# A change to a kernel

A Trainium2 kernel in raw Bass. Each change is traced through the code before it is run; then its result is given, and at the end why.

## The inputs

From the reference program:

~~~python
kernel_name = 'mk_vit_tower_cls_d1_tok_img768_r4_34ed23'
~~~

The reference program's inputs, by name, type and shape:

~~~text
x: float32 [16, 128, 128, 3]
cls_tok: float32 [1, 1, 192]
L0_tok_W: float32 [768, 192]
L0_tok_b: float32 [192]
L0_attn_Wq: float32 [12, 192, 16]
L0_attn_Wk: float32 [12, 192, 16]
L0_attn_Wv: float32 [12, 192, 16]
L0_attn_bq: float32 [12, 16]
L0_attn_bk: float32 [12, 16]
L0_attn_bv: float32 [12, 16]
L0_attn_Wo: float32 [192, 192]
L0_attn_bo: float32 [192]
L0_ffn_slot_params: float32 [192, 8, 4]
L0_ffn_scale: float32 []
L0_ffn_W_down: float32 [8, 192, 24]
L0_ffn_b_down: float32 [8, 24]
L0_ffn_W_up: float32 [8, 24, 192]
L0_ffn_b_up: float32 [8, 192]
~~~

## The kernel

This version passes the check below. Parts that the changes do not touch are left out, as marked.

~~~python
from contextlib import ExitStack
import concourse.bass as bass
from concourse import mybir
F32 = mybir.dt.float32
BF16 = mybir.dt.bfloat16
ALU = mybir.AluOpType
ACT = mybir.ActivationFunctionType
AX = mybir.AxisListType
B, NPATCH, D, PIX = 16, 64, 192, 768
HEADS, HD = 12, 16
TOK = NPATCH + 1
EXPERTS, SLOTS, HID = 8, 4, 24
NS = EXPERTS * SLOTS
PAIRS = B // 2
KC = 2
DC = D // KC
PC = PIX // 128
HC = HEADS // KC
HP = HEADS // 2
HPC = HP // KC
VW = 2 * HD + 2
QW = 32
NG = EXPERTS // 4
GROUPS = B // 4
EARLY_IMAGES = B - 4
ACT_HEADS = 3
SM_SCALE = HD ** -0.5
LN_EPS = 1e-5
L2_EPS = 1e-6
MASKED = -1e30
FIELDS_A = [("cls", D), ("btok", D), ("bq", KC), ("bk", KC), ("scale", 1)]
FIELDS_B = [("wq", KC * D), ("wk", KC * D), ("wv", KC * D)]
FIELDS_D = [("bo", D), ("bv", D)]
FIELDS_C = [("wo", KC * D), ("slots", KC * NS), ("wdown", KC * EXPERTS * QW), ("wup", NG * D), ("bdown", NG), ("bup", D)]
def width(fields):
    return sum(n for _, n in fields)
def offsets(fields):
    at, out = 0, {}
    for name, n in fields:
        out[name] = (at, n)
        at += n
    return out
def vit_tower_kernel(nc, xt, wtok, pack_a, pack_b, pack_d, pack_c, out_tok, out_cls):
    with ExitStack() as ctx:
        def sb(name, shape, dt=F32):
            return ctx.enter_context(nc.sbuf_tensor(name, shape, dt))
        def sem(name):
            return ctx.enter_context(nc.semaphore(name))
# ... lines 49 to 62 left out
        def field(name):
            for tile, fields in ((pa, FIELDS_A), (pb, FIELDS_B), (pc, FIELDS_C), (pd, FIELDS_D)):
                if name in offsets(fields):
                    a, n = offsets(fields)[name]
                    return tile[:, a:a + n]
# ... lines 68 to 117 left out
        disp = sb("disp", [64, 129])
        disp_t = sb("disp_t", [128, 64])
        disp_cls = sb("disp_cls", [64, 64])
        h_all = sb("h_all", [128, PAIRS, D])
# ... lines 122 to 148 left out
        bank = [ctx.enter_context(nc.psum_tensor(f"bank{i}", [128, 512], F32)) for i in (4, 5, 6, 7)]
        s_ps = ctx.enter_context(nc.psum_tensor("s_ps", [128, KC, 512], F32))
        pt_ps = ctx.enter_context(nc.psum_tensor("pt_ps", [128, 2, 512], F32))
        qx_ps, kl_ps, vm_ps, o_ps = bank
        cls_ps = pt_ps[:, 0, :]
        cls_end_ps = s_ps[:, 1, :]
# ... lines 155 to 165 left out
        (tok_done, ln1t_done, qk_done, v_done, s_done, pta_done, ptb_done, pv_done, ot_done, wo_done, xnt_done,
         ll_done, dc_done, xx_done) = (sem(n) for n in (
             "tok_done", "ln1t_done", "qk_done", "v_done", "s_done", "pta_done", "ptb_done", "pv_done", "ot_done",
             "wo_done", "xnt_done", "ll_done", "dc_done", "xx_done"))
        (h_ready, hbo_ready, ln1_step, ln1t_ready, q_ready, k_ready, km_act_ready, km_dve_ready, v_ready, smax_ready, ssub_ready,
         probs_ready, pta_ready, ptb_ready, pinv_ready, ctx_ready, ctxt_ready, h1_ready, ln2_step, xnt_ready,
         cmax_ready, cexp_ready, cinv_ready, comb_ready, dmax_ready, dexp_ready, dinv_ready, disp_ready,
         dcls_ready, dispt_ready, combt_ready, slots_ready) = (sem(n) for n in (
             "h_ready", "hbo_ready", "ln1_step", "ln1t_ready", "q_ready", "k_ready", "km_act_ready", "km_dve_ready",
             "v_ready",
             "smax_ready", "ssub_ready", "probs_ready", "pta_ready", "ptb_ready", "pinv_ready", "ctx_ready",
             "ctxt_ready", "h1_ready", "ln2_step", "xnt_ready", "cmax_ready", "cexp_ready", "cinv_ready",
             "comb_ready", "dmax_ready", "dexp_ready", "dinv_ready", "disp_ready", "dcls_ready", "dispt_ready",
             "combt_ready", "slots_ready"))
        passed = sem("passed")
        hid_done, hid_ready, ys_done, ys_ready, y_done, y_ready, yc_done, yc_ready, out_sp, out_act = (sem(n) for n in (
            "hid_done", "hid_ready", "ys_done", "ys_ready", "y_done", "y_ready", "yc_done", "yc_ready",
            "out_sp", "out_act"))
        SLOT_STEPS = 10
        WAIT_INPUTS, WAIT_NORM1, WAIT_COPY, WAIT_NORM2, WAIT_SOFTMAX, WAIT_ROUTING = (
            15, 8, 6, 13, 8, 20)
        IDENT, POWERS, HEAD_MASK, CAUSAL, CLS_HEADS, SLOT_MASK, CONSTANTS = 2, 5, 8, 12, 15, 18, 23
# ... lines 188 to 191 left out
        CLS = {name: i + 1 for i, name in enumerate(names)}
        def has(eng, s, n):
            if not isinstance(n, int) or n > 0:
                eng.wait_ge(s, n)
        def settled(eng):
            eng.sem_inc(passed, 1)
        def capped(n):
            return min(n, PAIRS) if isinstance(n, int) else n
        def all_slots(eng, run):
            def peeled(first, end):
                for t in range(first, end):
                    run(t, lambda k: 0 <= t + k < PAIRS)
            peeled(1, 2)
            with eng.Fori(2, PAIRS - 2) as t:
                run(t, lambda k: True)
            peeled(PAIRS - 2, PAIRS - 1)
        EARLY_CHUNKS = 4
        PC_PARTS = [slice(0, PC // 2), slice(PC // 2, PC)]
# ... lines 210 to 227 left out
        def _(pool):
            made = [0]
            def then(instruction):
                made[0] += 1
                instruction.then_inc(const_a, 1)
                pool.wait_ge(const_a, made[0])
            def keep(tile, compare, fill, base, pattern, channel):
                then(pool.affine_select(out=tile, in_=tile, compare_op=compare, fill=fill, base=base,
                                        pattern=pattern, channel_multiplier=channel))
# ... lines 237 to 252 left out
            def late_masks():
                then(pool.memset(slot_mask[:, :], 0.0))
                for b in range(2):
                    then(pool.memset(slot_mask[NS * b:NS * b + NS, 64 * (1 - b):64 * (1 - b) + 64], MASKED))
                then(pool.memset(cls_row_mask[:, :, :], 1.0))
                for b in range(4):
                    keep(cls_row_mask[NS * b:NS * b + NS], ALU.is_equal, 0.0, -b, [[-4, GROUPS], [1, B]], 0)
                assert made[0] == CONSTANTS
            def power(dst, src, exponents, step, n):
                pool.wait_ge(step, n)
                pool.tensor_tensor(dst, src, exponents, ALU.pow).then_inc(step, 1)
            def norm1_power(p):
                power(ln1_rstd[:, 1:2], ln1_rstd[:, 0:1], powers[:, 0:1], ln1_step, LN1_STEPS * p + 3)
            def residual(p):
                pool.wait_ge(h_ready, p + 1)
                pool.tensor_tensor(h_all[:, p, :], h_tok[:, :], b_o, ALU.add).then_inc(hbo_ready, 1)
            def norm2_powers(p):
                power(ln2_s[:, 2:4], ln2_s[:, 0:2], powers[:, 1:3], ln2_step, LN2_STEPS * p + 3)
            def cls_share(p):
                pool.wait_ge(disp_ready, p + 1)
                has(pool, xx_done, p)
                settled(pool)
                pool.tensor_scalar(disp_cls[:, :], ident[0:64, 0:64], disp[:, 128:129], None,
                                   ALU.mult).then_inc(dcls_ready, 1)
            def slot(t, there):
                norm2_powers(t - 1)
                if there(2):
                    norm1_power(t + 2)
                    residual(t + 2)
                cls_share(t - 1)
# ... lines 283 to 299 left out
        def _(pe):
            mm, tr = pe.matmul, pe.transpose
            def two_transposes(dst, src, rows):
                for kc in range(KC):
                    last = tr(dst[0:DC, kc * rows:(kc + 1) * rows], src[0:rows, kc * DC:(kc + 1) * DC],
                              ident[0:rows, 0:rows])
                return last
            def two_chunks(dst, lhs, rhs, first=True):
                for kc in range(KC):
                    last = mm(dst, lhs(kc), rhs(kc), start=first and kc == 0, stop=kc == KC - 1)
                return last
            def keep_clock(n, bank):
                for _ in range(n):
                    mm(bank[:, 0:2 * 128], idle[:, 0:128], idle[:, :], start=True, stop=True)
            def cls_part(result):
# ... lines 315 to 329 left out
                if result == "xn_turned":
                    pe.wait_ge(cls_step, CLS["xn"])
                    pe.wait_ge(q_ready, 2)
                    two_transposes(qx_ps, cls_xn, 64).then_inc(cls_step, 1)
                if result == "logits":
                    two_chunks(cls_end_ps[0:64, 0:NS], lambda k: cls_xn_t[:, k, :], lambda k: slot_dirs[:, k, 0, :])\
# ... lines 336 to 340 left out
            def queries_and_keys(p, early):
                if early:
                    pe.wait_ge(ln1t_ready, p + 1)
                    has(pe, combt_ready, p - 2)
                    has(pe, ctxt_ready, p - 1)
                for m in range(KC):
                    q_rhs = lambda k: ln1_t[:, k, :, 1:TOK]
                    k_rhs = lambda k: ln1_t[:, k, :, :]
                    two_chunks(qx_ps[0:DC, m * 128:(m + 1) * 128], lambda k: w_q[:, k, m * DC:(m + 1) * DC], q_rhs)
                    last = two_chunks(kl_ps[0:DC, m * 2 * TOK:(m + 1) * 2 * TOK],
                                      lambda k: w_k[:, k, m * DC:(m + 1) * DC], k_rhs)
                last.then_inc(qk_done, 1)
            def embedding(p, bank, first=False, chunks=range(PC)):
                if chunks.start == 0:
                    if not first:
                        pe.wait_ge(in_next, 16 * p)
                    has(pe, slots_ready, p - 3)
                    has(pe, v_ready, p - 1)
                x = xt_first if first else xt_next
                for c in chunks:
                    for i, part in enumerate(PC_PARTS):
                        if first and c == part.start:
                            pe.wait_ge(in_wt[i], 16)
                            pe.wait_ge(in_first[i], 16)
# ... lines 365 to 367 left out
            def values(p):
                has(pe, h_ready, capped(p + 2))
                two_chunks(vm_ps[0:64, 0:D], lambda k: ln1_t[:, k, 0, 1:TOK], lambda k: w_v[:, k, :])
                two_chunks(vm_ps[64:128, 0:D], lambda k: ln1_t[:, k, 1, 1:TOK], lambda k: w_v[:, k, :])\
                    .then_inc(v_done, 1)
            def scores(p, m, early):
                if m == 0:
                    if early and p == 0:
                        pe.wait_ge(const_a, CAUSAL)
                    pe.wait_ge(km_act_ready, p + 1)
# ... lines 378 to 387 left out
            def turn_probs(p):
                for m, turned in enumerate((pta_done, ptb_done)):
                    pe.wait_ge(probs_ready, KC * p + m + 1)
                    for i in range(HPC):
                        h = m * HC + 2 * i
                        last = tr(pt_ps[:, m, i * 128:(i + 1) * 128],
                                  probs[:, h:h + 2, :].rearrange("p h j -> p (h j)"), ident[:, :])
                    if m == KC - 1:
                        last = tr(pt_ps[0:HEADS, m, HPC * 128:(HPC + 1) * 128], probs_cls[:, :], ident[:, :])
                    last.then_inc(turned, 1)
            def context(p, early):
                pe.wait_ge(ptb_ready, p + 1)
                if early:
                    has(pe, h1_ready, p)
                    pe.wait_ge(v_ready, p + 1)
                if early and p == 0:
                    pe.wait_ge(cls_values, 1)
                mm(o_ps[:, 0:HP * VW], probs_cls_t[:, :], cls_v_heads[:, :, :].rearrange("h p w -> h (p w)"),
# ... lines 406 to 412 left out
            def turn_context(p, bank):
                pe.wait_ge(ctx_ready, p + 1)
                two_transposes(bank, ctx_n, 128).then_inc(ot_done, 1)
            def turn_norm1(p):
                pe.wait_ge(ln1_step, LN1_STEPS * (p + 1))
                has(pe, ctx_ready, p - 1)
                two_transposes(o_ps, ln1, 128).then_inc(ln1t_done, 1)
            def projection(p, early):
                has(pe, ln1t_ready, capped(p + 3))
                if early:
                    pe.wait_ge(ctxt_ready, p + 1)
                two_chunks(o_ps[:, 0:D], lambda k: ctx_t[:, k, :], lambda k: w_o[:, k, :]).then_inc(wo_done, 1)
            def turn_norm2(p, tokens, bank):
                pe.wait_ge(ln2_step, LN2_STEPS * (p + 1))
                has(pe, q_ready, capped(p + 3))
                two_transposes(bank, tokens, 128).then_inc(xnt_done, 1)
            def logits(p, early):
                pe.wait_ge(xnt_ready, p + 1)
                if early:
                    has(pe, k_ready, capped(p + 3))
                if early and p == 0:
                    pe.wait_ge(cls_xn_col, 1)
                    pe.wait_ge(const_a, SLOT_MASK)
                    pe.wait_ge(slot_step, SLOT_STEPS)
                two_chunks(kl_ps[:, 0:NS], lambda k: xn_t[:, k, 0:128], lambda k: slot_dirs[:, k, 0, :])
                mm(kl_ps[0:64, 64:64 + 129], ident_b[0:64, 0:64], slot_mask[:, :], start=True, stop=False)
                two_chunks(kl_ps[0:64, 64:64 + 129],
                           lambda k: slot_dirs[:, k, :, :].rearrange("p b s -> p (b s)"),
                           lambda k: xn_t[:, k, :], first=False).then_inc(ll_done, 1)
            def turn_weights(p):
                pe.wait_ge(disp_ready, p + 1)
                settled(pe)
                tr(qx_ps[:, 128:256], comb[:, :, :, :].rearrange("p c b s -> p (c b s)"), ident[:, :])
                tr(qx_ps[:, 0:64], disp[:, 0:128], ident[0:64, 0:64]).then_inc(dc_done, 1)
            def slot_inputs(p, tokens):
                pe.wait_ge(dispt_ready, p + 1)
                pe.wait_ge(dcls_ready, p + 1)
                has(pe, v_ready, capped(p + 3))
                for kc in range(KC):
                    mm(vm_ps[0:DC, kc * 64:(kc + 1) * 64], tokens[:, kc * DC:(kc + 1) * DC], disp_t[:, :],
                       start=True, stop=False)
                    last = mm(vm_ps[0:DC, kc * 64:(kc + 1) * 64], cls_xn[:, kc * DC:(kc + 1) * DC],
                              disp_cls[:, :], start=False, stop=True)
                last.then_inc(xx_done, 1)
            def slot(t, there):
                early = isinstance(t, int)
                if early and t == 1:
                    pe.wait_ge(cls_xn_col, 1)
                if there(1):
                    queries_and_keys(t + 1, early)
                if there(2):
                    embedding(t + 2, vm_ps)
                else:
                    pe.wait_ge(slots_ready, PAIRS - 3)
                    pe.wait_ge(v_ready, PAIRS - 1)
                    keep_clock(WAIT_NORM2, vm_ps)
                turn_norm2(t - 1, xn, qx_ps)
                turn_probs(t)
                logits(t - 1, early)
                context(t, early)
                values(t + 1)
                scores(t + 1, 0, early)
                turn_weights(t - 1)
                turn_context(t, kl_ps)
                if there(2):
                    turn_norm1(t + 2)
                scores(t + 1, 1, early)
                slot_inputs(t - 1, xn)
                projection(t, early)
            def hidden_units(images):
                for n in range(EXPERTS):
                    g, j = divmod(n, 4)
                    at = g * 64 + images.start * SLOTS
                    last = two_chunks(hid_ps[32 * j:32 * j + 32, at:at + len(images) * SLOTS],
                                      lambda k: w_down[:, k, n, :],
                                      lambda k: slots_t[:, k, images.start:images.stop, n * SLOTS:(n + 1) * SLOTS])
                last.then_inc(hid_done, 1)
            def slot_outputs(c):
                for g in range(NG):
                    if c == GROUPS - 1:
                        pe.wait_ge(hid_ready, EXPERTS + 4 * (g + 1))
                    last = mm(ys_bank[c][:, 0:D],
                              hidden[:, g, 4 * c:4 * c + 4, :, :].rearrange("p b e s -> p (b e s)"),
                              w_up[:, g, :], start=g == 0, stop=g == NG - 1)
                last.then_inc(ys_done, 1)
            def token_outputs(p):
                pe.wait_ge(combt_ready, p + 1)
                if p == 0:
                    pe.wait_ge(h1_ready, PAIRS)
                pe.wait_ge(ys_ready, max(p // 2 + 1, min(p + 1, len(y_bank))))
                has(pe, y_ready, p + 1 - len(y_bank))
                half = slice(64 * (p % 2), 64 * (p % 2) + 64)
                mm(y_bank[p % 3][:, 0:D], comb_t[half, p, :], y_slots[half, p // 2, :], start=True, stop=True)\
                    .then_inc(y_done, 1)
            def cls_outputs(c):
                pe.wait_ge(ys_ready, c + 1)
                last = mm(yc_ps[0:B, 0:D], cls_comb_t[:, c, :], y_slots[:, c, :], start=c == 0, stop=c == GROUPS - 1)
                if c == GROUPS - 1:
                    last.then_inc(yc_done, 1)
            pe.wait_ge(idle_ready, 1)
            keep_clock(WAIT_INPUTS, vm_ps)
            embedding(0, tok_first_ps, True)
            embedding(1, tok_second_ps)
            keep_clock(WAIT_NORM1, qx_ps)
            pe.wait_ge(const_a, IDENT)
            turn_norm1(0)
            cls_part("ln_turned")
            keep_clock(WAIT_COPY, qx_ps)
            pe.wait_ge(cls_step, CLS["ln_t"])
            pe.wait_ge(in_b, 16)
            queries_and_keys(0, True)
            turn_norm1(1)
            values(0)
            cls_part("v_ps")
            pe.wait_ge(q_ready, 1)
            pe.wait_ge(k_ready, 1)
            queries_and_keys(1, True)
            cls_part("v_turned")
            scores(0, 0, True)
            scores(0, 1, True)
            cls_part("wo_ps")
            embedding(2, vm_ps, chunks=range(0, EARLY_CHUNKS))
            pe.wait_ge(cls_bo, 1)
            turn_probs(0)
            embedding(2, vm_ps, chunks=range(EARLY_CHUNKS, PC))
            context(0, True)
            values(1)
            scores(1, 0, True)
            turn_context(0, kl_ps)
            cls_part("xn_turned")
            turn_norm1(2)
            scores(1, 1, True)
            projection(0, True)
            all_slots(pe, slot)
            pe.wait_ge(ssub_ready, KC * PAIRS)
            pe.wait_ge(slots_ready, EARLY_IMAGES // 2)
            hidden_units(range(0, EARLY_IMAGES))
            cls_part("logits")
            turn_probs(PAIRS - 1)
            pe.wait_ge(v_ready, PAIRS)
            keep_clock(WAIT_SOFTMAX, vm_ps)
            context(PAIRS - 1, True)
            turn_norm2(PAIRS - 2, xn, qx_ps)
            turn_context(PAIRS - 1, last_context_ps)
            logits(PAIRS - 2, True)
            cls_part("comb_turned")
            projection(PAIRS - 1, True)
            keep_clock(WAIT_ROUTING, vm_ps)
            turn_weights(PAIRS - 2)
            turn_norm2(PAIRS - 1, xn_last, last_norm2_ps)
            pe.wait_ge(cls_step, CLS["comb_t"])
            pe.wait_ge(hid_ready, EXPERTS)
            slot_outputs(0)
            logits(PAIRS - 1, True)
            slot_inputs(PAIRS - 2, xn)
            slot_outputs(1)
            slot_outputs(2)
            turn_weights(PAIRS - 1)
            token_outputs(0)
            keep_clock(WAIT_COPY, kl_ps)
            slot_inputs(PAIRS - 1, xn_last)
            token_outputs(1)
            keep_clock(WAIT_COPY, kl_ps)
            pe.wait_ge(slots_ready, PAIRS)
            hidden_units(range(EARLY_IMAGES, B))
            for p in range(2, EARLY_IMAGES // 2):
                token_outputs(p)
            cls_outputs(0)
            slot_outputs(GROUPS - 1)
            cls_outputs(1)
            cls_outputs(2)
            token_outputs(PAIRS - 2)
            token_outputs(PAIRS - 1)
            cls_outputs(GROUPS - 1)
        @block.vector
        def _(dve):
            dve.memset(table[:, :], 0.0)
            dve.memset(idle[:, :], 0.0).then_inc(idle_ready, 1)
            dve.memset(v_pairs[:, :, :, :], 0.0).then_inc(slot_step, 1)
            dve.memset(comb[:, :, :, :], 0.0).then_inc(slot_step, 1)
            dve.memset(hidden[:, :, :, :, :], 0.0).then_inc(hidden_zero, 1)
            dve.wait_ge(slot_step, 2)
            dve.memset(v_pairs[0:64, :, :, 2 * HD:2 * HD + 1], 1.0).then_inc(slot_step, 1)
            dve.memset(v_pairs[64:128, :, :, 2 * HD + 1:VW], 1.0).then_inc(slot_step, 1)
            def cls_statistics():
                dve.bn_stats(c_bn[:, :], cls_in[0:64]).then_inc(cls_step, 1)
                dve.wait_ge(cls_step, CLS["stats"])
                dve.bn_aggr(c_mv[:, :], c_bn[:, :]).then_inc(cls_step, 1)
                dve.wait_ge(cls_step, CLS["mean"])
                dve.tensor_scalar(c_rstd[:, 0:1], c_mv[:, 1:2], LN_EPS, None, ALU.add).then_inc(cls_step, 1)
            def cls_norm():
                dve.wait_ge(cls_step, CLS["rstd"])
                dve.tensor_scalar(cls_ln[:, :], cls_in[0:64], c_mv[:, 0:1], c_rstd[:, 1:2], ALU.subtract, ALU.mult)\
                   .then_inc(cls_step, 1)
            def cls_value():
                dve.wait_ge(in_d, 16)
                dve.wait_ge(cls_step, CLS["v_ps"])
                dve.tensor_tensor(cls_v[:, :], cls_ps[0:64, 0:D], b_v[0:64], ALU.add).then_inc(cls_step, 1)
                dve.wait_ge(cls_step, CLS["v"])
                dve.tensor_copy(cls_v_heads[:, :, 0:2 * HD], cls_v[0:HEADS].rearrange("h (p w) -> h p w", p=HP))\
                   .then_inc(cls_step, 1)
                dve.wait_ge(cls_step, CLS["v_heads"])
                dve.wait_ge(const_a, CLS_HEADS)
                dve.tensor_tensor(cls_v_heads[:, :, 0:2 * HD], cls_v_heads[:, :, 0:2 * HD],
                                  cls_head_mask[:, :, 0:2 * HD], ALU.mult)
                dve.tensor_copy(cls_v_heads[:, :, 2 * HD:VW], cls_head_mask[:, :, 2 * HD:VW])\
                   .then_inc(cls_values, 1)
            def norm2_variance(bn, mv, s, src, step, base):
                settled(dve)
                dve.bn_stats(bn[:, :], src).then_inc(step, 1)
                dve.wait_ge(step, base + 1)
                settled(dve)
                dve.bn_aggr(mv[:, :], bn[:, :]).then_inc(step, 1)
                dve.wait_ge(step, base + 2)
                dve.tensor_scalar(s[:, 0:1], mv[:, 1:2], LN_EPS, None, ALU.add)
                dve.tensor_scalar(s[:, 1:2], mv[:, 1:2], float(D), None, ALU.mult).then_inc(step, 1)
            def norm2_scaled(mv, s, src, dst, step, base):
                dve.wait_ge(step, base + 4)
                dve.tensor_scalar(s[:, 4:5], s[:, 2:3], L2_EPS, s[:, 3:4], ALU.mult, ALU.add).then_inc(step, 1)
                dve.wait_ge(step, base + 5)
                dve.reciprocal(s[:, 5:6], s[:, 4:5]).then_inc(step, 1)
                dve.wait_ge(step, base + 6)
                dve.tensor_scalar(dst, src, mv[:, 0:1], s[:, 5:6], ALU.subtract, ALU.mult).then_inc(step, 1)
            def cls_output():
                dve.wait_ge(cls_step, CLS["wo_ps"])
                dve.tensor_tensor(cls_h[:, :], cls_ps[0:64, 0:D], b_o[0:64], ALU.add).then_inc(cls_bo, 1)
                dve.wait_ge(cls_bo, 1)
                dve.tensor_tensor(cls_h[:, :], cls_h[:, :], cls_in[0:64], ALU.add).then_inc(cls_step, 1)
                dve.wait_ge(cls_step, CLS["h"])
                norm2_variance(c2_bn, c2_mv, c2_s, cls_h[:, :], cls_step, CLS["h"])
            def cls_norm2():
                norm2_scaled(c2_mv, c2_s, cls_h[:, :], cls_xn[:, :], cls_step, CLS["h"])
            def cls_largest_logit():
                dve.wait_ge(cls_step, CLS["logits"])
                dve.tensor_reduce(cc_max[:, :], cls_end_ps[0:64, 0:NS], AX.X, ALU.max, negate=True)\
                   .then_inc(cls_step, 1)
            def cls_weights():
                dve.wait_ge(cls_step, CLS["exp"])
                dve.reciprocal(cc_inv[:, :], cc_sum[:, :]).then_inc(cls_step, 1)
                dve.wait_ge(cls_step, CLS["inv"])
                dve.tensor_scalar(cc[:, :, :], cc_exp[:, :].unsqueeze(1).to_broadcast([64, 4, NS]), cc_inv[:, 0:1], None,
                                  ALU.mult).then_inc(cls_step, 1)
            def cls_rows():
                dve.wait_ge(cls_step, CLS["comb_turned"])
                dve.wait_ge(const_a, CONSTANTS)
                dve.tensor_scalar(cls_comb_t[:, :, :], cls_row_mask[:, :, :], cls_end_ps[:, 0:1], None, ALU.mult)\
                   .then_inc(cls_step, 1)
            def slot_squares():
                dve.wait_ge(in_c, 16)
                dve.tensor_tensor(slot_sq[:, :, :], slots_in, slots_in, ALU.mult).then_inc(slot_step, 1)
                dve.wait_ge(slot_step, 5)
                dve.tensor_reduce(slot_ss[:, :, :], slot_sq[:, :, :].rearrange("d k (n s) -> d k s n", s=SLOTS),
                                  AX.X, ALU.add).then_inc(slot_step, 1)
            def slot_directions():
                dve.wait_ge(slot_step, 7)
                dve.tensor_scalar(slot_ss[:, :, :], slot_ss[:, :, :], L2_EPS, None, ALU.add).then_inc(slot_step, 1)
                dve.wait_ge(slot_step, 8)
                dve.reciprocal(slot_inv[:, :, :], slot_ss[:, :, :]).then_inc(slot_step, 1)
                dve.wait_ge(slot_step, 9)
                dve.tensor_scalar(slot_inv[:, :, :], slot_inv[:, :, :], slot_scale[0:DC], None, ALU.mult)\
                   .then_inc(slot_inv_ready, 1)
                dve.wait_ge(slot_inv_ready, 1)
                for k in range(KC):
                    for b in range(2):
                        last = dve.tensor_tensor(
                            slot_dirs[:, k, b, :].rearrange("d (n s) -> d n s", s=SLOTS),
                            slots_in[:, k, :].rearrange("d (n s) -> d n s", s=SLOTS),
                            slot_inv[:, k, :].unsqueeze(1).to_broadcast([DC, EXPERTS, SLOTS]), ALU.mult)
                last.then_inc(slot_step, 1)
            def largest_scores(p):
                src = s_ps[:, :, 0:HC * TOK].rearrange("p m (h j) -> p m h j", j=TOK)
                for m in range(KC):
                    dve.wait_ge(s_done, KC * p + m + 1)
                    dve.tensor_reduce(s_max[:, m * HC:(m + 1) * HC], src[:, m], AX.X, ALU.max).then_inc(smax_ready, 1)
                for m in range(KC):
                    dve.wait_ge(smax_ready, KC * p + m + 1)
                    has(dve, probs_ready, KC * (p - 1) + m + 1)
                    dve.tensor_tensor(
                        s_sub[:, m * HC:(m + 1) * HC, :], src[:, m],
                        s_max[:, m * HC:(m + 1) * HC].unsqueeze(2).to_broadcast([128, HC, TOK]), ALU.subtract)\
                       .then_inc(ssub_ready, 1)
            def residual_and_variance(p):
                dve.wait_ge(wo_done, p + 1)
                dve.wait_ge(hbo_ready, p + 1)
                dve.tensor_tensor(h_all[:, p, :], o_ps[:, 0:D], h_all[:, p, :], ALU.add).then_inc(h1_ready, 1)
                dve.wait_ge(h1_ready, p + 1)
                norm2_variance(ln2_bn, ln2_mv, ln2_s, h_all[:, p, :], ln2_step, LN2_STEPS * p)
            def norm2(p, tokens):
                if tokens is xn:
                    has(dve, xx_done, p)
                norm2_scaled(ln2_mv, ln2_s, h_all[:, p, :], tokens[:, :], ln2_step, LN2_STEPS * p)
            def spread_keys(p, early):
                dve.wait_ge(k_ready, p + 1)
                has(dve, s_done, KC * p)
                if early and p == 0:
                    dve.wait_ge(const_a, HEAD_MASK)
                for h in range(ACT_HEADS, HC):
                    last = dve.tensor_scalar(k_heads[:, :, :, h, :],
                                             k_t[:, :, :].rearrange("d m (b j) -> d m b j", j=TOK),
                                             head_mask[:, h:h + 1], None, ALU.mult)
                last.then_inc(km_dve_ready, 1)
            def norm1_statistics(p, bank):
                dve.wait_ge(tok_done, p + 1)
                has(dve, hbo_ready, p)
                has(dve, ln1_step, LN1_STEPS * p)
                dve.tensor_tensor(h_tok[:, :], bank[:, 0:D], b_tok, ALU.add).then_inc(h_ready, 1)
                dve.wait_ge(h_ready, p + 1)
                dve.bn_stats(ln1_bn[:, :], h_tok[:, :]).then_inc(ln1_step, 1)
                dve.wait_ge(ln1_step, LN1_STEPS * p + 1)
                settled(dve)
                dve.bn_aggr(ln1_mv[:, :], ln1_bn[:, :]).then_inc(ln1_step, 1)
                dve.wait_ge(ln1_step, LN1_STEPS * p + 2)
                dve.tensor_scalar(ln1_rstd[:, 0:1], ln1_mv[:, 1:2], LN_EPS, None, ALU.add).then_inc(ln1_step, 1)
            def norm1(p):
                dve.wait_ge(ln1_step, LN1_STEPS * p + 4)
                has(dve, ln1t_done, p)
                dve.tensor_scalar(ln1[:, :], h_tok[:, :], ln1_mv[:, 0:1], ln1_rstd[:, 1:2],
                                  ALU.subtract, ALU.mult).then_inc(ln1_step, 1)
            def largest_logits(p):
                dve.wait_ge(ll_done, p + 1)
                has(dve, cexp_ready, p)
                has(dve, dexp_ready, p)
                dve.tensor_reduce(c_max[:, :], kl_ps[:, 0:NS], AX.X, ALU.max, negate=True).then_inc(cmax_ready, 1)
                dve.tensor_reduce(d_max[:, :], kl_ps[0:64, 64:64 + 129], AX.X, ALU.max, negate=True)\
                   .then_inc(dmax_ready, 1)
            def normalise_context(p):
                dve.wait_ge(pv_done, p + 1)
                o = o_ps[:, 0:HP * VW].rearrange("p (i w) -> p i w", w=VW)
                dve.reciprocal(p_inv[:, :].rearrange("p (i e) -> p i e", e=2), o[:, :, 2 * HD:VW])\
                   .then_inc(pinv_ready, 1)
                dve.wait_ge(pinv_ready, p + 1)
                has(dve, ot_done, p)
                dve.tensor_tensor(
                    ctx_n[:, :].rearrange("p (i e d) -> p i e d", e=2, d=HD),
                    o[:, :, 0:2 * HD].rearrange("p i (e d) -> p i e d", e=2),
                    p_inv[:, :].rearrange("p (i e) -> p i e", e=2).unsqueeze(3).to_broadcast([128, HP, 2, HD]),
                    ALU.mult).then_inc(ctx_ready, 1)
            def routing_weights(p):
                dve.wait_ge(cexp_ready, p + 1)
                dve.reciprocal(c_inv[:, :], c_sum[:, :]).then_inc(cinv_ready, 1)
                dve.wait_ge(dexp_ready, p + 1)
                dve.reciprocal(d_inv[:, :], d_sum[:, :]).then_inc(dinv_ready, 1)
                dve.wait_ge(cinv_ready, p + 1)
                has(dve, dc_done, p)
                has(dve, dcls_ready, p)
                for b in range(2):
                    rows = slice(64 * b, 64 * b + 64)
                    last = dve.tensor_scalar(comb[rows, :, b, :], c_exp[rows].unsqueeze(1).to_broadcast([64, 2, NS]),
                                             c_inv[rows, 0:1], None, ALU.mult)
                last.then_inc(comb_ready, 1)
                dve.wait_ge(dinv_ready, p + 1)
                dve.tensor_scalar(disp[:, :], d_exp[:, :], d_inv[:, 0:1], None, ALU.mult).then_inc(disp_ready, 1)
            def spread_values(p):
                dve.wait_ge(v_done, p + 1)
                has(dve, pv_done, p)
                for b in range(2):
                    rows = slice(64 * b, 64 * b + 64)
                    for e in range(2):
                        head = lambda x: x[rows].rearrange("p (i e d) -> p e i d", e=2, d=HD)[:, e]
                        last = dve.tensor_tensor(v_pairs[64 * e:64 * e + 64, b, :, HD * e:HD * e + HD],
                                                 head(vm_ps[:, 0:D]), head(b_v), ALU.add)
                last.then_inc(v_ready, 1)
            def slot(t, there):
                early = isinstance(t, int)
                largest_scores(t)
                residual_and_variance(t - 1)
                if early and t == 1:
                    slot_directions()
                norm2(t - 1, xn)
                spread_keys(t + 1, early)
                if there(2):
                    norm1_statistics(t + 2, vm_ps)
                largest_logits(t - 1)
                if there(2):
                    norm1(t + 2)
                routing_weights(t - 1)
                normalise_context(t)
                spread_values(t + 1)
            def slot_biases(c):
                dve.wait_ge(ys_done, c + 1)
                dve.tensor_tensor(y_slots[:, c, :], ys_bank[c][:, 0:D], b_up, ALU.add).then_inc(ys_ready, 1)
            def token_residual(p):
                dve.wait_ge(y_done, p + 1)
                dve.tensor_tensor(h_all[:, p, :], y_bank[p % 3][:, 0:D], h_all[:, p, :], ALU.add).then_inc(y_ready, 1)
            dve.wait_ge(in_a, 16)
            norm1_statistics(0, tok_first_ps)
            cls_statistics()
            norm1(0)
            cls_norm()
            norm1_statistics(1, tok_second_ps)
            norm1(1)
            cls_value()
            spread_keys(0, True)
            spread_values(0)
            slot_squares()
            largest_scores(0)
            cls_output()
            spread_keys(1, True)
            norm1_statistics(2, vm_ps)
            normalise_context(0)
            cls_norm2()
            norm1(2)
            spread_values(1)
            all_slots(dve, slot)
            largest_scores(PAIRS - 1)
            residual_and_variance(PAIRS - 2)
            norm2(PAIRS - 2, xn)
            cls_largest_logit()
            normalise_context(PAIRS - 1)
            cls_weights()
            largest_logits(PAIRS - 2)
            residual_and_variance(PAIRS - 1)
            routing_weights(PAIRS - 2)
            cls_rows()
            norm2(PAIRS - 1, xn_last)
            slot_biases(0)
            largest_logits(PAIRS - 1)
            routing_weights(PAIRS - 1)
            slot_biases(1)
            slot_biases(2)
            for p in range(EARLY_IMAGES // 2):
                token_residual(p)
            slot_biases(GROUPS - 1)
            for p in range(EARLY_IMAGES // 2, PAIRS):
                token_residual(p)
            dve.wait_ge(yc_done, 1)
            dve.tensor_tensor(cls_out[:, :], yc_ps[0:B, 0:D], cls_h[0:B, :], ALU.add).then_inc(yc_ready, 1)
        @block.scalar
        def _(act):
            for i, part in enumerate(PC_PARTS):
                act.dma_start(xt_first[:, part, :], xt[0, :, part, :]).then_inc(in_first[i], 16)
            act.dma_start(xt_next[:, :, :], xt[1]).then_inc(in_next, 16)
            act.dma_start(pd[:, :], pack_d).then_inc(in_d, 16)
            def load_table(function, into):
                act.wait_ge(idle_ready, 1)
                act.activation(table[:, into:into + 1], table[:, 0:1], function)
            def halves_of(ps, n):
                return ps[0:DC, 0:2 * n].rearrange("p (k r) -> p k r", k=KC)
            def exponentials(p):
                has(act, ptb_done, p)
                for m in range(KC):
                    heads = slice(m * HC, (m + 1) * HC)
                    act.wait_ge(ssub_ready, KC * p + m + 1)
                    last = act.activation(probs[:, heads, :], s_sub[:, heads, 1:TOK], ACT.Exp, scale=SM_SCALE)
                    if m == KC - 1:
                        last = act.activation(probs_cls[:, :], s_sub[:, :, 0], ACT.Exp, scale=SM_SCALE)
                    last.then_inc(probs_ready, 1)
            def queries(p):
                act.wait_ge(qk_done, p + 1)
                has(act, s_done, KC * p)
                for m in range(KC):
                    last = act.activation(q_t[:, m, :], qx_ps[0:DC, m * 128:(m + 1) * 128], ACT.Identity,
                                          bias=b_q[0:DC, m:m + 1])
                last.then_inc(q_ready, 1)
            def keys(p):
                has(act, km_dve_ready, p)
                for m in range(KC):
                    last = act.activation(k_t[:, m, :], kl_ps[0:DC, m * 2 * TOK:(m + 1) * 2 * TOK], ACT.Identity,
                                          bias=b_k[0:DC, m:m + 1])
                last.then_inc(k_ready, 1)
            def spread_keys(p, early):
                if early and p == 0:
                    act.wait_ge(const_a, HEAD_MASK)
                act.wait_ge(k_ready, p + 1)
                for h in range(ACT_HEADS):
                    last = act.activation(k_heads[:, :, :, h, :],
                                          k_t[:, :, :].rearrange("d m (b j) -> d m b j", j=TOK), ACT.Copy,
                                          scale=head_mask[:, h:h + 1])
                last.then_inc(km_act_ready, 1)
            def turned_norm2(p, bank):
                act.wait_ge(xnt_done, p + 1)
                has(act, ll_done, p)
                act.activation(xn_t[:, :, 0:128], halves_of(bank, 128), ACT.Copy).then_inc(xnt_ready, 1)
            def turned_probs(p):
                act.wait_ge(pta_done, p + 1)
                has(act, pv_done, p)
                turned = pt_ps[:, :, 0:HPC * 128].rearrange("p m (i q) -> p m i q", i=HPC)
                act.activation(probs_t[:, 0:HPC, :], turned[:, 0], ACT.Copy).then_inc(pta_ready, 1)
                act.wait_ge(ptb_done, p + 1)
                act.activation(probs_cls_t[:, :], pt_ps[0:HEADS, 1, HPC * 128:(HPC + 1) * 128], ACT.Copy)
                act.activation(probs_t[:, HPC:HP, :], turned[:, 1], ACT.Copy).then_inc(ptb_ready, 1)
            def routing(p):
                act.wait_ge(cmax_ready, p + 1)
                act.wait_ge(dmax_ready, p + 1)
                has(act, comb_ready, p)
                act.activation(c_exp[:, :], kl_ps[:, 0:NS], ACT.Exp, bias=c_max[:, 0:1],
                               accum_out=c_sum[:, 0:1]).then_inc(cexp_ready, 1)
                has(act, disp_ready, p)
                act.activation(d_exp[:, :], kl_ps[0:64, 64:64 + 129], ACT.Exp, bias=d_max[:, 0:1],
                               accum_out=d_sum[:, 0:1]).then_inc(dexp_ready, 1)
            def turned_weights(p):
                act.wait_ge(dc_done, p + 1)
                has(act, xx_done, p)
                act.activation(disp_t[:, :], qx_ps[:, 0:64], ACT.Copy).then_inc(dispt_ready, 1)
                act.activation(comb_t[:, p, :], qx_ps[:, 128:256], ACT.Copy).then_inc(combt_ready, 1)
            def turned_context(p, bank):
                act.wait_ge(ot_done, p + 1)
                has(act, wo_done, p)
                act.activation(ctx_t[:, :, :], halves_of(bank, 128), ACT.Copy).then_inc(ctxt_ready, 1)
            def turned_norm1(p):
                act.wait_ge(ln1t_done, p + 1)
                has(act, v_done, p)
                for k in range(KC):
                    last = act.activation(ln1_t[:, k, :, 1:TOK],
                                          o_ps[0:DC, k * 128:(k + 1) * 128].rearrange("p (b r) -> p b r", b=2),
                                          ACT.Copy)
                last.then_inc(ln1t_ready, 1)
            def slot_inputs(p):
                act.wait_ge(xx_done, p + 1)
                act.activation(slots_t[:, :, bass.ds(2 * p, 2), :].rearrange("d k b s -> d k (b s)"),
                               halves_of(vm_ps, 64), ACT.Copy).then_inc(slots_ready, 1)
            def slot(t, there):
                exponentials(t)
                queries(t + 1)
                keys(t + 1)
                spread_keys(t + 1, False)
                turned_norm2(t - 1, qx_ps)
                turned_probs(t)
                routing(t - 1)
                turned_weights(t - 1)
                turned_context(t, kl_ps)
                if there(2):
                    turned_norm1(t + 2)
                slot_inputs(t - 1)
            def hidden_units(images):
                for n in range(EXPERTS):
                    g, j = divmod(n, 4)
                    rows = slice(32 * j, 32 * j + 32)
                    at = g * 64 + images.start * SLOTS
                    act.activation(hidden[rows, g, images.start:images.stop, n, :],
                                   hid_ps[rows, at:at + len(images) * SLOTS].rearrange("p (b s) -> p b s", s=SLOTS),
                                   ACT.Gelu, bias=b_down[rows, g:g + 1]).then_inc(hid_ready, 1)
            turned_norm1(0)
            act.wait_ge(cls_step, CLS["ln_turned"])
            act.activation(ln1_t[:, :, :, 0], halves_of(cls_ps, 64)[:, :, 0:2], ACT.Copy)
            act.activation(cls_ln_t[:, :, :], halves_of(cls_ps, 64), ACT.Copy).then_inc(cls_step, 1)
            queries(0)
            keys(0)
            turned_norm1(1)
            spread_keys(0, True)
            act.wait_ge(cls_step, CLS["v_turned"])
            act.activation(cls_v_t[:, :, :], halves_of(cls_ps, 64), ACT.Copy).then_inc(cls_step, 1)
            queries(1)
            keys(1)
            exponentials(0)
            turned_probs(0)
            spread_keys(1, True)
            turned_context(0, kl_ps)
            act.wait_ge(cls_step, CLS["xn_turned"])
            act.activation(cls_xn_t[:, :, :], halves_of(qx_ps, 64), ACT.Copy).then_inc(cls_step, 1)
            act.activation(xn_t[:, :, 128:129], halves_of(qx_ps, 64)[:, :, 0:1], ACT.Copy).then_inc(cls_xn_col, 1)
            turned_norm1(2)
            all_slots(act, slot)
            exponentials(PAIRS - 1)
            turned_probs(PAIRS - 1)
            turned_norm2(PAIRS - 2, qx_ps)
            act.wait_ge(cls_step, CLS["max"])
            act.activation(cc_exp[:, :], cls_end_ps[0:64, 0:NS], ACT.Exp, bias=cc_max[:, 0:1],
                           accum_out=cc_sum[:, 0:1]).then_inc(cls_step, 1)
            turned_context(PAIRS - 1, last_context_ps)
            routing(PAIRS - 2)
            act.wait_ge(hid_done, 1)
            act.wait_ge(hidden_zero, 1)
            hidden_units(range(0, EARLY_IMAGES))
            turned_norm2(PAIRS - 1, last_norm2_ps)
            turned_weights(PAIRS - 2)
            load_table(ACT.Exp, 1)
            routing(PAIRS - 1)
            slot_inputs(PAIRS - 2)
            load_table(ACT.Gelu, 2)
            turned_weights(PAIRS - 1)
            slot_inputs(PAIRS - 1)
            act.wait_ge(hid_done, 2)
            hidden_units(range(EARLY_IMAGES, B))
            act.wait_ge(y_ready, PAIRS - 1)
            act.dma_start(out_tok[:, PAIRS - 2, :], h_all[:, PAIRS - 2, :]).then_inc(out_act, 16)
            act.wait_ge(out_act, 16)
def _packed(np, fields, arrays, rows):
    got = np.zeros((rows, width(fields)), np.float32)
    at = 0
    for name, n in fields:
        a = arrays[name]
        got[:a.shape[0], at:at + n] = a.reshape(a.shape[0], n)
        at += n
    return got
def kernel(**inputs):
    import numpy as np
    import concourse.bacc as bacc
    from concourse.bass_utils import run_bass_kernel_spmd
    a = {k.removeprefix("L0_"): np.asarray(v) for k, v in inputs.items()}
    side = 8
    x = a["x"].reshape(PAIRS, 2, side, 16, side, 16, 3).transpose(0, 3, 5, 6, 1, 2, 4)
    x = x.reshape(PAIRS, PC, 128, 128).transpose(0, 2, 1, 3)
    wt = a["tok_W"].reshape(PC, 128, D).transpose(1, 0, 2)
    def rows(v, n=128):
        return np.broadcast_to(v.reshape(1, -1), (n, v.size))
    def chunks(w):
        return w.reshape(KC, DC, -1).transpose(1, 0, 2)
    def heads(w):
        return chunks(w.transpose(1, 0, 2).reshape(D, D))
    wdown = np.zeros((DC, KC, EXPERTS, QW), np.float32)
    wdown[:, :, :, :HID] = chunks(a["ffn_W_down"].transpose(1, 0, 2)).reshape(DC, KC, EXPERTS, HID)
    wup = np.zeros((4, QW, NG, D), np.float32)
    wup[:, :HID] = a["ffn_W_up"].reshape(NG, 4, HID, D).transpose(1, 2, 0, 3)
# ... lines 1017 to 1031 left out
    for name, v in (("xt", x), ("wtok", wt), ("pack_a", pack_a), ("pack_b", pack_b), ("pack_d", pack_d), ("pack_c", pack_c)):
        arrays[name] = np.ascontiguousarray(v)
        args.append(nc.dram_tensor(name, arrays[name].shape, F32, kind="ExternalInput").ap())
    args.append(nc.dram_tensor("out_tok", (128, PAIRS, D), F32, kind="ExternalOutput").ap())
    args.append(nc.dram_tensor("out_cls", (B, D), F32, kind="ExternalOutput").ap())
# ... lines 1037 to 1043 left out
~~~

## The check

Each version is built for the chip and then run in the instruction-level simulator with its race detector on. The run must end, and the outputs must be finite and agree with the reference within bounds. A version can fail by a data race, a semaphore race, a deadlock, NaN or inf, wrong values, a read of memory that it has not written, or a refusal by the build. The simulator fills memory that was never written with NaN and refuses most reads of bytes that still belong to an earlier tile.

## Change 1, to the kernel above

~~~diff
--- before.py
+++ after.py
@@ -569,17 +569,16 @@
             slot_outputs(2)
             turn_weights(PAIRS - 1)
             token_outputs(0)
-            keep_clock(WAIT_COPY, kl_ps)
+            token_outputs(1)
             slot_inputs(PAIRS - 1, xn_last)
-            token_outputs(1)
-            keep_clock(WAIT_COPY, kl_ps)
+            token_outputs(2)
+            cls_outputs(0)
             pe.wait_ge(slots_ready, PAIRS)
             hidden_units(range(EARLY_IMAGES, B))
-            for p in range(2, EARLY_IMAGES // 2):
+            for p in range(3, EARLY_IMAGES // 2):
                 token_outputs(p)
-            cls_outputs(0)
+            cls_outputs(1)
             slot_outputs(GROUPS - 1)
-            cls_outputs(1)
             cls_outputs(2)
             token_outputs(PAIRS - 2)
             token_outputs(PAIRS - 1)
@@ -830,6 +829,9 @@
             routing_weights(PAIRS - 1)
             slot_biases(1)
             slot_biases(2)
+            dve.wait_ge(dc_done, PAIRS)
+            dve.wait_ge(xx_done, PAIRS - 1)
+            dve.tensor_copy(disp_t[:, :], qx_ps[:, 0:64]).then_inc(dispt_ready, 1)
             for p in range(EARLY_IMAGES // 2):
                 token_residual(p)
             slot_biases(GROUPS - 1)
@@ -903,7 +905,8 @@
             def turned_weights(p):
                 act.wait_ge(dc_done, p + 1)
                 has(act, xx_done, p)
-                act.activation(disp_t[:, :], qx_ps[:, 0:64], ACT.Copy).then_inc(dispt_ready, 1)
+                if not (isinstance(p, int) and p == PAIRS - 1):
+                    act.activation(disp_t[:, :], qx_ps[:, 0:64], ACT.Copy).then_inc(dispt_ready, 1)
                 act.activation(comb_t[:, p, :], qx_ps[:, 128:256], ACT.Copy).then_inc(combt_ready, 1)
             def turned_context(p, bank):
                 act.wait_ge(ot_done, p + 1)
~~~

### Trace

1. The hunks in order.
- PE tail: both `keep_clock(WAIT_COPY, kl_ps)` calls go. `token_outputs(1)` moves before `slot_inputs(PAIRS - 1, xn_last)`. `token_outputs(2)` and `cls_outputs(0)` move before the wait for `slots_ready` 8. `cls_outputs(1)` moves before `slot_outputs(GROUPS - 1)`.
- DVE tail: waits for `dc_done` 8 and `xx_done` 7, then a copy of `qx_ps[:, 0:64]` to `disp_t` that increments `dispt_ready`.
- ACT `turned_weights`: the `disp_t` copy is skipped for integer p = 7. The `comb_t` copy from `qx_ps[:, 128:256]` stays.

2. Does the skip hit exactly one call? `all_slots` runs t = 1, t = 2..5 in the loop and t = 6, so p = t-1 covers 0..5. The tail calls p = 6 and p = 7. ACT therefore increments `dispt_ready` seven times and DVE once, for a total of 8. PE's last wait is `dispt_ready` >= 8, so the count agrees.

3. Can DVE's increment stand in for one of ACT's? DVE first waits for `xx_done` 7. That comes from `slot_inputs(6)` on PE, which itself waited for `dispt_ready` 7. All seven ACT increments precede the DVE one, and the wait for 8 needs both engines. The semaphore use is ordered.

4. Is `disp_t` safe to overwrite? Its previous reader is `slot_inputs(6)`, whose last matmul increments `xx_done` to 7. DVE waits for that, and the earlier ACT write is ordered through the same chain. The next reader, `slot_inputs(7)`, waits for `dispt_ready` 8. The copy is [128,64] fp32 from PSUM to SBUF, which VectorE may do.

5. Is there a cycle? On PE, `turn_weights(7)` needs `disp_ready` 8, which `routing_weights(7)` gives before the new DVE waits. `slot_outputs(1)` and `slot_outputs(2)` precede `turn_weights(7)`, so `slot_biases(1)` and `slot_biases(2)` finish. `token_outputs(1)` needs `ys_ready` 2 and `token_outputs(2)` needs 3; both are met. `token_outputs(3)` needs `y_ready` 1, from `token_residual(0)` after the copy; the copy needs only `dc_done` 8 and `xx_done` 7, both issued earlier. ACT's `slot_inputs(7)` needs `xx_done` 8, which follows `dispt_ready` 8. No cycle appears.

6. Do the early token outputs overwrite a live result? For p = 1 and p = 2 `has(pe, y_ready, ...)` asks for nothing, since three banks are in rotation. `combt_ready` 2 and 3 are long met. The `ys_ready` terms 2 and 3 cover the biases read, and the data in `y_slots[:, 0]` and `y_slots[:, 1]` are written by then. The bank names behind `y_bank`, `ys_bank` and `yc_ps` are left out.

7. `cls_outputs(0)` needs `ys_ready` 1, already met, and `cls_outputs(1)` needs 2. Start is still only at c = 0 and stop at c = 3. What the moved wait covered: `slots_ready` 8 implied that ACT had finished both its `qx_ps` reads and its `vm_ps` read. If `yc_ps` were either of those banks, the earlier matmul would be unordered with them. That line is left out and cannot decide. The removed `keep_clock` calls carried no wait and produced no data.

8. What orders the new DVE read of `qx_ps` against its neighbours? The PE writes in `turn_weights(7)` end with `dc_done` 8, which DVE waits for. A later PE write to that bank after `slot_inputs(7)` follows `dispt_ready` 8, so it is behind the DVE read. ACT is the other reader: after `act.wait_ge(dc_done, p + 1)` and `has(act, xx_done, p)` it runs the `comb_t` copy from `qx_ps[:, 128:256]`.

9. Can those two reads be in the bank together? Both engines wait for the same two values, `dc_done` 8 and `xx_done` 7. DVE then reads columns 0:64 and ACT reads columns 128:256, over all 128 partitions of one 2 KiB bank. ACT waits on nothing from DVE's copy, and DVE does not wait for `combt_ready` 8. Before the change both copies sat in ACT's FIFO. The Trainium skill's PSUM page states that ScalarE and VectorE reads of one bank and quadrant collide even at disjoint columns, and that colliding reads return wrong data. ACT's preceding table load may shift its read later, but that is timing and not an ordering.

10. Does the rest of the kernel keep such reads apart? In `routing`, ACT waits for `dmax_ready` as well as `cmax_ready` before the `c_exp` read of `kl_ps`, although `c_exp` uses only `c_max`. That wait keeps DVE's second reduction off the bank. The new pair has no such wait.

11. Counts, slots and semaphore ownership close. The certain missing order is DVE's `disp_t` copy against ACT's `comb_t` copy in the `qx_ps` bank; the unseen bank of `yc_ps` is a second, merely possible hazard. The forecast is a PSUM bank conflict reported as a race, with doubt over whether the detector objects to two reads.

Verdict before the run: it fails with a data race (chance of passing: 36 in 100).

### Result

The version failed with a data race.

~~~text
PsumBankConflict: PSUM bank conflict (core 0): DVE READ(bank4) and the earlier Activation READ(bank4) both use PSUM bank 0, partitions 0-31, and nothing orders them: the earlier instruction is Activation instruction #194 and engine DVE is only synchronized with Activation instructions through #191.
Prior Instruction I-1677 : ACT Activation wait:S[xx_done]>=7 out=[dt.float32@comb_t_set+896:[[1024, 128], [1, 128]]] in=[dt.float32@bank4_set+128:[[512, 128], [1, 128]], 0, 1, 0] func=ActivationFunctionType.Copy  update:S[combt_ready]++1
Current Instruction I-1377 : DVE TensorCopy wait:S[xx_done]>=7 out=[dt.float32@disp_t_set:[[64, 128], [1, 64]]] in=[dt.float32@bank4_set:[[512, 128], [1, 64]]]  update:S[dispt_ready]++1
~~~

## Trying a fix

Step 9 found this: ACT I-1677 reads bank4 columns from 128 for comb_t, DVE I-1377 reads its start for disp_t, and both wait only for xx_done 7. ACT must wait for dispt_ready 8; PE then needs combt_ready 8 before token_outputs(2), whose bank is left out.

~~~diff
--- before.py
+++ after.py
@@ -572,4 +572,5 @@
             token_outputs(1)
             slot_inputs(PAIRS - 1, xn_last)
+            pe.wait_ge(combt_ready, PAIRS)
             token_outputs(2)
             cls_outputs(0)
@@ -906,5 +907,7 @@
                 act.wait_ge(dc_done, p + 1)
                 has(act, xx_done, p)
-                if not (isinstance(p, int) and p == PAIRS - 1):
+                if isinstance(p, int) and p == PAIRS - 1:
+                    act.wait_ge(dispt_ready, PAIRS)
+                else:
                     act.activation(disp_t[:, :], qx_ps[:, 0:64], ACT.Copy).then_inc(dispt_ready, 1)
                 act.activation(comb_t[:, p, :], qx_ps[:, 128:256], ACT.Copy).then_inc(combt_ready, 1)
~~~

DVE's increment of dispt_ready to 8 now precedes ACT's last comb_t read, so the two bank reads cannot meet. DVE's copy needs only dc_done 8 and xx_done 7, both reached earlier, so no cycle closes; PE's new wait follows the same chain. The remaining risk is that token_outputs(2) or cls_outputs(0) writes vm_ps or another live bank behind the left-out names, which the first message may have hidden. Chance of passing: 77 in 100.

The patched version failed with a data race.

~~~text
PsumBankConflict: PSUM bank conflict (core 0): PE WRITE(bank6) and the earlier Activation READ(bank6) both use PSUM bank 2, partitions 0-31, and nothing orders them: the earlier instruction is Activation instruction #192 and engine PE is only synchronized with Activation instructions through #191. Two engines may not access one 2048-byte PSUM bank within the same 32-partition quadrant at the same time, reads included and whether or not their bytes overlap (here partitions 0-95 on Activation and 0-95 on PE): the bank is one single-ported RAM per partition and the hardware does not arbitrate. On trn2 the NEFF runs to completion and NRT reports TRAINIUM_NC_ERROR_TYPE_PSUM_COLLISION (NRT_EXEC_COMPLETED_WITH_ERR, code 1004), a colliding read can return corrupted data and a colliding Activation or DVE write is mostly dropped; measured for every pairing of a PE write, an Activation read or write and a DVE read or write in one block, clean across quadrants and across banks. Order the two with a semaphore wait, or put them on different banks. (neuron-cc's scheduler fences such pairs, in a pas
~~~

### A second try, on top of the first

The qx_ps fault is gone; another that it hid now shows, and the first patch supplied nothing for it. The message, cut at its end, names bank6, which is vm_ps. PE's write on partitions 0-95 is slot_inputs(PAIRS - 1, xn_last). Activation #192 is the copy in ACT's slot_inputs(PAIRS - 2), which increments slots_ready to 7. Before change 1, ACT raised dispt_ready to 8 after that copy, so PE's wait covered the read. Now DVE raises it after xx_done 7, which says only that PE filled vm_ps, not that ACT has read it. The moved disp_t copy set this off. PE must wait for slots_ready 7 before overwriting vm_ps; a wait there leaves DVE's copy free to run early.

~~~diff
--- before.py
+++ after.py
@@ -571,4 +571,5 @@
             token_outputs(0)
             token_outputs(1)
+            pe.wait_ge(slots_ready, PAIRS - 1)
             slot_inputs(PAIRS - 1, xn_last)
             pe.wait_ge(combt_ready, PAIRS)
~~~

ACT's seventh slot copy increments slots_ready to 7 and needs only xx_done 7, so PE gets the missing order on vm_ps without a cycle. ACT's eighth increment still follows PE's xx_done 8, so the count stays exact. The combt_ready wait covers qx_ps for later writes. What remains is the left-out bank of token_outputs(2) and cls_outputs(0): were it vm_ps, ACT's last read would still be unordered. Chance of passing: 77 in 100.

The patched version passed the check.

The run confirms the order on `vm_ps` in the simulator; the patched version was not run on a chip. The patch cures the fault, and gives up starting PE's last slot product before ACT's seventh slot copy. DVE could instead wait for `slots_ready` 7 before its copy, which delays that copy. The first try's `combt_ready` 8 wait guessed at left-out banks, and no run shows a need for it. The first try says that both `qx_ps` reads wait only for `xx_done` 7 and that ACT must wait for DVE; both also wait for `dc_done` 8, and the order could be the other way round. A DVE wait for `combt_ready` 8 before its copy would by the code order both `qx_ps` and `vm_ps`, since ACT's seventh slot copy precedes that increment in its queue; that version was not run.

## Why change 1 failed

Two rules decide the case. The first is the one the Trainium skill's PSUM page gives and step 9 applies: ScalarE and VectorE reads of one bank and quadrant need an order, even at disjoint columns. In the passing kernel ACT's in-order queue gave it. The page measured wrong data for such reads, so a chip is harmed where they overlap.

The second run shows the other: a semaphore count raised by compute instructions carries the order of the queue that raises it. An increment moved to another engine vouches for the old engine's earlier reads only as far as the new engine's own waits cover them. ACT's in-order queue put its `vm_ps` read ahead of the old increment; DVE's queue does not.

The trace in hindsight. The forecast was right, for the reported cause; step 9 decided it.

Step 11 is false: "Counts, slots and semaphore ownership close. The certain missing order is DVE's `disp_t` copy against ACT's `comb_t` copy". A second order was certainly missing, the one on `vm_ps`. Step 2 checked only the count of 7 plus 1, step 3 only the order of the increments, and step 4 followed only `disp_t`.

Steps 6 and 7 rest partly on left-out lines: the length of `y_bank` and the banks behind `y_bank`, `ys_bank` and `yc_ps`. The patched version keeps `token_outputs(2)` and `cls_outputs(0)` ahead of the `slots_ready` 8 wait and passes, so the simulator finds no fault there once `combt_ready` 8 is awaited. The first message settles that the checker objects to two reads.

To carry over. When one of two copies out of the same PSUM bank and quadrant moves to another engine, check that something orders the two reads. Then list what the old engine's increment implied through its queue, such as earlier reads of other banks, and find what orders those now.
